# A change to a kernel

A Trainium2 kernel in raw Bass. Each change is traced through the code before it is run; then its result is given, and at the end why.

## The inputs

From the reference program:

~~~python
kernel_name = 'mk_early_fusion_d2_tok_img256_r4_02622d'
~~~

The reference program's inputs, by name, type and shape:

~~~text
x: float32 [8, 3, 64, 64]
txt: float32 [8, 77, 64]
L0_tok_ln1_g: float32 [192]
L0_tok_ln1_b: float32 [192]
L0_tok_W1: float32 [192, 64]
L0_tok_b1: float32 [64]
L0_tok_ln2_g: float32 [64]
L0_tok_ln2_b: float32 [64]
L0_tok_Wp1: float32 [64, 64]
L0_tok_bp1: float32 [64]
L0_tok_lnp_g: float32 [64]
L0_tok_lnp_b: float32 [64]
L0_tok_Wp2: float32 [64, 64]
L0_tok_bp2: float32 [64]
L0_attn_ln_g: float32 [64]
L0_attn_ln_b: float32 [64]
L0_attn_w_qkv: float32 [64, 768]
L0_attn_w_out: float32 [256, 64]
L0_attn_b_out: float32 [64]
L0_attn_res_kernel: float32 [8, 1, 33, 1]
L0_ffn_Wr: float32 [64, 8]
L0_ffn_br: float32 [8]
L0_ffn_ln_g: float32 [8, 64]
L0_ffn_ln_b: float32 [8, 64]
L0_ffn_W1: float32 [8, 64, 256]
L0_ffn_b1: float32 [8, 256]
L0_ffn_W2: float32 [8, 256, 64]
L0_ffn_b2: float32 [8, 64]
L1_attn_e: float32 [4, 512, 64]
L1_attn_p: float32 [512, 64]
L1_attn_ln_scale: float32 [64]
L1_attn_W_q: float32 [8, 64, 64]
L1_attn_W_k: float32 [8, 64, 64]
L1_attn_W_v: float32 [8, 64, 64]
L1_attn_W_o: float32 [64, 512]
L1_attn_gamma: float32 [1, 8, 1, 1]
L1_ffn_sW1: float32 [64, 64]
L1_ffn_sb1: float32 [64]
L1_ffn_sW2: float32 [64, 128]
L1_ffn_sb2: float32 [128]
L1_ffn_sW3: float32 [128, 64]
L1_ffn_sb3: float32 [64]
L1_ffn_eW1: float32 [4, 64, 128]
L1_ffn_eb1: float32 [4, 128]
L1_ffn_eW2: float32 [4, 128, 64]
L1_ffn_eb2: float32 [4, 64]
L1_ffn_eW3: float32 [4, 64, 64]
L1_ffn_eb3: float32 [4, 64]
L1_ffn_gW: float32 [64, 4]
L1_ffn_gb: float32 [4]
~~~

## The kernel

This version passes the check below. Parts that the changes do not touch are left out, as marked.

~~~python
from contextlib import ExitStack
import numpy as np
import concourse.bass as bass
from concourse import mybir
F32 = mybir.dt.float32
F32R = mybir.dt.float32r
ALU = mybir.AluOpType
ACT = mybir.ActivationFunctionType
AX = mybir.AxisListType
B = 8
D = 64
NI = 64
# ... lines 13 to 19 left out
NL = LM - ZL + 1
U = NI + NX + 1
UT = U // 2
KP = 96
UL = U + KP
H = 8
DH = 32
# ... lines 27 to 33 left out
TT = 90
NT = 3
SW = NL + DH
ITERS = 6
# ... lines 38 to 43 left out
SIG = 11.0 / 16.0
N_S = -3.5 * SIG
S_D = 27.0 / 32.0
# ... lines 47 to 77 left out
W_P1, W_P2, W_QKV, W_R, W_G, W_S1, W_S2, W_E1, W_Q, W_K, W_VT, W_OT, W_F1 = (
# ... lines 79 to 89 left out
def program(nc, xpatch, txt, w1, ln1, vec, mat, wide, const, taps, out):
    with ExitStack() as ctx:
# ... lines 92 to 94 left out
        def sem(name):
            if name not in sems:
                sems[name] = nc.alloc_semaphore(name=name)
            return sems[name]
# ... lines 99 to 102 left out
        PS = ctx.enter_context(nc.psum_tensor("PS", [128, 8, 512], F32))
        CO = sb("CO", [128, C_W])
        VE = sb("VE", [128, V_W])
        MA = sb("MA", [128, W_E1])
# ... lines 107 to 118 left out
        RC = sb("RC", [NL, 1])
        RCK = sb("RCK", [NL, 1])
        HT = sb("HT", [KP, B, NP])
# ... lines 122 to 125 left out
        HU = fs("HU", [KP, B, U])
        XL = fs("XL", [D, B, U])
        HX = fs("HX", [D, B, U])
        XAP = fs("XAP", [KP, B, UL])
        XC = fs("XC", [D, B, CW])
        AA = fs("AA", [128, B, H, SW])
# ... lines 132 to 144 left out
        def batches(eng, body):
            with eng.Fori(0, B // 2 - 1) as i:
                body(i, 0, True)
                body(i, 1, True)
            body(B // 2 - 1, 0, True)
            body(B // 2 - 1, 1, False)
        def warm(function):
            nc.scalar.activation(WU[:, :], CO[0:1, 0:1], function)
        def need(eng, *waits):
            for name, value in waits:
                eng.wait_ge(sem(name), value)
# ... lines 156 to 160 left out
        def ln_pe(pe, tag, src, ready, chunks, width, norms=1):
# ... lines 162 to 164 left out
            for c in range(chunks):
                o = c % 2 * D
                last = nc.tensor.matmul(PS[o:o + D, c // 2, 0:width], CO[0:KP, C_CEN:C_CEN + D], src(c),
# ... lines 168 to 189 left out
        def ln_act(act, tag, chunks, width, twice):
# ... lines 191 to 202 left out
            for n in range(len(twice)):
                for p in range(chunks // 2):
                    k = slice(2 * p * len(firsts), 2 * (p + 1) * len(firsts))
                    m = 2 * len(firsts)
                    nc.scalar.copy(LSW[0:size, n, k, :], LST[0:size, n, k].unsqueeze(2).broadcast_to([size, m, D])
# ... lines 208 to 226 left out
        def short_ln_pe(pe, tag, src, ready, chunks, width):
            pe.wait_ge(*ready)
            for c in range(chunks):
                o = c % 2 * D
                last = nc.tensor.matmul(PS[o:o + D, c // 2, 0:width], CO[0:KP, C_CEN:C_CEN + D], src(c),
# ... lines 232 to 261 left out
        S = ExitStack()
        def ts(name, shape, dt=F32):
            return S.enter_context(nc.sbuf_tensor(name, shape, dt))
# ... lines 265 to 271 left out
        TK = ts("TK", [KP, 512])
# ... lines 273 to 283 left out
        with nc.Block() as block:
# ... lines 285 to 298 left out
            def _(act):
                act.wait_ge(sem("patches"), 48)
                act.dma_start(WI[:, :], wide).then_inc(sem("wides"), 16)
                act.dma_start(MA[:, :], mat[:, 0:W_E1]).then_inc(sem("mats"), 16)
# ... lines 303 to 315 left out
                nc.scalar.mul(WVO[:, :, :], PS[:, 5, :].rearrange("p (h o) -> p h o", h=H),
                              VE[:, V_LS:V_LS + 1]).then_inc(sem("wvo"), 1)
                act.wait_ge(sem("pool_raw"), 2)
                nc.scalar.mul(XAP[0:D, :, U + 1:U + NL], XAP[0:D, :, U + 1:U + NL], 1.0 / GRP).then_inc(sem("pooled"), 1)
            @block.gpsimd
            def _(pool):
                for k, pad in enumerate((TK[D:KP, :], HU[D:KP, :, :], HU[0:D, :, U - 1:U], XC[:, :, :],
                                         XAP[D:KP, :, :], XAP[0:D, :, U - 1:U + 1], XAP[0:D, :, U + NL:UL],
                                         HT[0:D, :, N:NP], HT[D:KP, :, :], AA[D:128, :, :, :])):
# ... lines 325 to 336 left out
                for k, (y, w, n) in enumerate(((Y_S1, MA[:, W_S1:W_E1], Y_E1), (Y_E1, MB[:, 0:Y_F1 - Y_E1], Y_F1 - Y_E1),
# ... lines 338 to 349 left out
            def _(pe):
# ... lines 351 to 365 left out
                nc.tensor.matmul(PS[0:D, 3, :], MA[0:D, W_P1:W_P1 + D], TN[:, :], start=True, stop=True).then_inc(sem("tok2"), 1)
                short_ln_pe(pe, "tp", half_tk, (sem("tok2_b"), 1), 2, TS // 2)
                pe.wait_ge(sem("silu"), 1)
                nc.tensor.matmul(PS[0:D, 4, :], MA[0:D, W_P2:W_P2 + D], TN[:, :], start=True, stop=True).then_inc(sem("tok3"), 1)
# ... lines 370 to 383 left out
            def _(dve):
# ... lines 385 to 416 left out
                v.tensor_scalar(XAP[0:D, :, 0:U - 1], HX[:, :, 0:U - 1], VE[0:D, V_GA:V_GA + 1], VE[0:D, V_BA:V_BA + 1],
# ... lines 418 to 420 left out
                v.tensor_copy(XC[0:D, :, HALO:HALO + COPIES * NI].rearrange("p b (r n) -> p b r n", r=COPIES),
                              XAP[0:D, :, 0:NI].unsqueeze(2).broadcast_to([D, B, COPIES, NI])).then_inc(sem("seq_built"), 1)
                v.tensor_copy(XC[0:D, :, HALO + COPIES * NI:HALO + N], XAP[0:D, :, NI:NI + NX]).then_inc(sem("seq_built"), 1)
                dve.wait_ge(sem("seq_built"), 2)
                first = GRP - PAD % GRP
                v.tensor_reduce(XAP[0:D, :, U + 1:U + 2], XC[0:D, :, HALO:HALO + first], AX.X, ALU.add
                                ).then_inc(sem("pool_raw"), 1)
                v.tensor_reduce(XAP[0:D, :, U + 2:U + NL],
# ... lines 429 to 433 left out
                dve.wait_ge(sem("wides"), 16)
                v.tensor_scalar(NG[:, :], WI[:, X_GAM:X_GAM + H + 2], -1.0, None, ALU.mult)
                v.tensor_tensor(FB1[:, :], PS[:, 3, 0:2 * E0], WI[:, X_B1:X_B1 + 2 * E0], ALU.add).then_inc(sem("fb1"), 1)
        phase_over()
        S.close()
        S = ExitStack()
        QM = ts("QM", [128, 2, UL])
        KM = ts("KM", [128, 2, UL])
        VU = ts("VU", [128, 3, 2, H * DH])
        M3 = ts("M3", [NL, 2, 4])
        E3 = ts("E3", [NL, H, U])
        Z3 = ts("Z3", [NL, 4, H])
        P3 = ts("P3", [128, 2, H, NL])
        M1 = ts("M1", [UT, 2, 4, 2])
        E1_ = ts("E1_", [UT, H, 2, NL])
# ... lines 449 to 455 stand in the diff
        UU = ts("UU", [128, 2, H, DH])
        OC = ts("OC", [128, 2, N])
        QL = STD[:, :].rearrange("p (s j b n) -> p s j b n", s=3, j=4, b=2)
        DD = ts("DD", [NL, 2, 2, NL])
        EE = ts("EE", [NL, 2, H, NL])
        MX = ts("MX", [NL, 2, 4])
        ZZ = ts("ZZ", [NL, 2, 3, H])
        ZR = ts("ZR", [NL, 2, H])
        CX = ts("CX", [DH, 3])
        CT = ts("CT", [NL, 1])
        CG = ts("CG", [DH, DH])
        ON = ts("ON", [DH, NL])
        SL = ts("SL", [NL, 2 * DH - 1])
        WX = ts("WX", [128, 2, NL])
        SCORES, PROJ, PINV, TAIL = 0, 4, 4, 6
        SUMS, TOPS = 3, 1
        PADS = 6
        STEPS = 2 * ITERS
        heads4 = lambda x: x.rearrange("p (g n) -> p g n", g=4)
        by_row = lambda x: x.rearrange("p (k r) n -> p r k n", k=2)
        SMALL = slice(NL, SW)
        def upto(b, n, k):
            return b * n + k
        def bank(b, x):
            return x + 4 if b == 0 else x
        def quad(b, rows, width):
            return PS[0:rows, bank(b, 0):bank(b, 0) + 4, 0:width]
# ... lines 483 to 497 stand in the diff
                                                MA[0:KP, W_QKV + 512:W_QKV + 768], start=True, stop=True)
                    last.then_inc(sem("f_v"), 1)
                def scores3(b):
                    pe.wait_ge(sem("f_q"), upto(b, 1, 1))
                    pe.wait_ge(sem("f_k"), upto(b, 1, 1))
                    pe.wait_ge(sem("f_vu"), upto(b, 1, 1))
                    if b == 0:
                        pe.wait_ge(sem("n_qk"), B)
                    for hh in range(2):
                        for r in range(4):
                            rows = slice(32 * r, 32 * r + 32)
                            last = nc.tensor.matmul(PS[0:NL, bank(b, r), hh * U:(hh + 1) * U], QM[rows, hh, U:U + NL],
                                                    KM[rows, hh, 0:U], start=True, stop=True)
                    last.then_inc(sem("f_s3"), 1)
                def scores1(b):
                    pe.wait_ge(sem("f_e3"), upto(b, 1, 1))
                    for hh in range(2):
                        for t in range(2):
                            for r in range(4):
                                rows = slice(32 * r, 32 * r + 32)
                                c = (2 * hh + t) * NL
                                last = nc.tensor.matmul(PS[0:UT, bank(b, r), c:c + NL], QM[rows, hh, t * UT:(t + 1) * UT],
                                                        KM[rows, hh, U:U + NL], start=True, stop=True)
                    last.then_inc(sem("f_s1"), 1)
                def turn3(b):
                    pe.wait_ge(sem("f_sub1"), upto(b, 2, 2))
                    for t in range(2):
                        for h in range(H):
                            last = nc.tensor.transpose(PS[0:UT, bank(b, 2 * t + h // 4), h % 4 * NL:(h % 4 + 1) * NL],
                                                       E3[:, h, t * UT:(t + 1) * UT], ident[0:NL, 0:NL])
                        last.then_inc(sem("f_t3"), 1)
                def weigh(b):
                    pe.wait_ge(sem("f_p3"), upto(b, 2, 2))
                    for hh in range(2):
                        for t in range(2):
                            for r in range(4):
                                h = 4 * hh + r
                                last = nc.tensor.matmul(PS[32 * r:32 * r + 32, bank(b, 0), hh * NL:(hh + 1) * NL],
                                                        VU[:, b % 3, t, h * DH:(h + 1) * DH], P3[:, t, h, :],
                                                        start=t == 0, stop=t == 1, skip_group_check=True)
                    last.then_inc(sem("f_wt"), 1)
                def turn_weighed(b):
                    pe.wait_ge(sem("f_wx"), upto(b, 1, 1))
                    for hh in range(2):
                        last = nc.tensor.transpose(PS[0:NL, bank(b, 1), hh * 128:(hh + 1) * 128], WX[:, hh, :], ident)
                    last.then_inc(sem("f_w"), 1)
                def turn1(b):
                    pe.wait_ge(sem("f_p1"), upto(b, 1, 1))
                    pe.wait_ge(sem("f_w0"), upto(b, 1, 1))
                    for h in range(H):
                        for t in range(2):
                            c = h % 2 * U + t * UT
                            last = nc.tensor.transpose(PS[0:NL, h // 2, c:c + UT], P1[:, 2 * h + t, :], ident[0:UT, 0:UT])
                        if h % 4 == 3:
# ... lines 552 to 562 stand in the diff
                    for q in range(2):
                        c0 = NL if n and it == ITERS - 1 else 0
                        if n:
                            pe.wait_ge(sem("f_n"), upto(b, STEPS, 2 * it + q + 1))
                        elif it:
# ... lines 568 to 574 stand in the diff
                        last.then_inc(sem("f_m2" if n else "f_m1"), 1)
                def attend(b, hh):
                    if hh == 0:
                        pe.wait_ge(sem("f_u"), upto(b, 1, 1))
                        pe.wait_ge(sem("f_pt"), upto(b, 2, 2))
                        if b:
                            pe.wait_ge(sem("f_res"), upto(b - 1, 3, 3))
                    heads = [(32 * r, 4 * hh + r) for r in range(4)]
                    for c, h in heads:
                        nc.tensor.matmul(PS[c:c + 32, TAIL + hh, 0:COPIES * NI], UU[:, b % 2, h, :],
                                         PT[:, b % 2, h, 0:NI].unsqueeze(1).broadcast_to([128, COPIES, NI]),
                                         start=True, stop=False, skip_group_check=True)
                    for c, h in heads:
                        nc.tensor.matmul(PS[c:c + 32, TAIL + hh, COPIES * NI:N], UU[:, b % 2, h, :],
                                         PT[:, b % 2, h, NI:NI + NX], start=False, stop=False, skip_group_check=True)
                    for c, h in heads:
                        nc.tensor.matmul(PS[c:c + 32, TAIL + hh, 0:T0W], VU[:, b % 3, 0, h * DH:(h + 1) * DH],
                                         TP[:, h, 0:T0W], start=False, stop=False, skip_group_check=True)
                    for c, h in heads:
                        last = nc.tensor.matmul(PS[c:c + 32, TAIL + hh, T1C:N], VU[:, b % 3, 1, h * DH:(h + 1) * DH],
                                                TP[:, h, T0W:T0W + N - T1C], start=False, stop=True, skip_group_check=True)
                    last.then_inc(sem("f_o"), 1)
                def out_proj(b):
                    pe.wait_ge(sem("f_oo"), upto(b, 1, 1))
                    for hh in range(2):
# ... lines 600 to 607 stand in the diff
                        if b and k in BACK:
                            BACK[k](b - 1)
                        if b + 1 < B and k in FRONT:
# ... lines 611 to 616 stand in the diff
                    for j in range(2):
                        w = W_QKV + (2 * part + j) * 128
                        last = nc.tensor.matmul(PS[:, PROJ, j * 2 * KP:(j + 1) * 2 * KP].rearrange("p (b n) -> p b n", b=2),
                                                MA[0:KP, w:w + 128], XAP[:, 2 * p:2 * p + 2, U:UL], start=True, stop=True)
                    last.then_inc(sem("n_proj"), 1)
                def scores(i):
                    pe.wait_ge(sem("n_qk"), 2 * (i // 2) + 2)
                    if i:
                        pe.wait_ge(sem("n_sub"), i)
                        pe.wait_ge(sem("n_half"), i)
                    for h in range(H):
                        r, hh = h % 4, h // 4
                        rows = slice(32 * r, 32 * r + 32)
                        last = nc.tensor.matmul(PS[0:KP, SCORES + r, hh * KP:(hh + 1) * KP], QL[rows, i // 2 % 3, hh, i % 2, :],
                                                QL[rows, i // 2 % 3, 2 + hh, i % 2, :], start=True, stop=True)
                    last.then_inc(sem("n_score"), 1)
                def sums(i):
                    pe.wait_ge(sem("n_a"), i + 1)
                    for h in range(H):
                        c = i * H + h
                        last = nc.tensor.matmul(PS[KP:128, SUMS, c // DH * NL:(c // DH + 1) * NL],
# ... lines 638 to 644 stand in the diff
                for i in range(B):
                    scores(i)
                    if i + 1 < B // 2:
                        proj(i + 1, 0)
                    if i >= 2:
                        sums(i - 2)
                    if i in ALONG:
                        ALONG[i](0)
                    if i + 1 < B // 2:
                        proj(i + 1, 1)
                sums(B - 2)
                sums(B - 1)
                weigh(0)
                pe.wait_ge(sem("n_diag"), 1)
                pe.wait_ge(sem("n_ones"), 1)
                pe.wait_ge(sem("n_sub"), B)
                pe.wait_ge(sem("n_half"), B)
                nc.tensor.matmul(PS[0:NL, TOPS, 0:DH], ON[:, :], CG[:, :], start=True, stop=True).then_inc(sem("n_tops"), 1)
                turn_weighed(0)
                start(0)
                pe.wait_ge(sem("n_rck"), 1)
                turn1(0)
                for b in range(B):
                    body(b)
                attend(B - 1, 0)
                attend(B - 1, 1)
                out_proj(B - 1)
            @block.scalar
            def _(act):
                def query(b):
                    act.wait_ge(sem("f_pq"), upto(b, 1, 1))
                    nc.scalar.mul(QM[:, :, :], PS[:, bank(b, 1), 0:2 * UL].rearrange("p (j n) -> p j n", j=2), SC
                                  ).then_inc(sem("f_q"), 1)
                def exps3(b):
                    act.wait_ge(sem("f_m3"), upto(b, 1, 1))
                    for h in range(H):
                        r, hh = h % 4, h // 4
                        last = nc.scalar.activation(E3[:, h, :], PS[0:NL, bank(b, r), hh * U:(hh + 1) * U], ACT.Exp,
                                                    bias=M3[:, hh, r:r + 1], accum_out=Z3[:, 1, h:h + 1])
                    last.then_inc(sem("f_e3"), 1)
                def exps1(b):
                    act.wait_ge(sem("f_sub1"), upto(b, 2, 2))
                    nc.scalar.activation(E1_[:, :, :, :], E1_[:, :, :, :], ACT.Exp).then_inc(sem("f_e1"), 1)
                def turned3(b):
                    for t in range(2):
                        act.wait_ge(sem("f_t3"), upto(b, 2, t + 1))
                        src = PS[0:UT, bank(b, 2 * t):bank(b, 2 * t) + 2, 0:4 * NL]
                        dst = P3[0:UT, t, :, :].rearrange("p (k g) n -> p k (g n)", k=2)
                        nc.scalar.mul(dst, src, CO[0:UT, C_KW + t:C_KW + t + 1]).then_inc(sem("f_p3"), 1)
                def turned1(b):
                    for s in range(2):
                        act.wait_ge(sem("f_t1"), upto(b, 2, s + 1))
                        nc.scalar.copy(PT[0:NL, b % 2, 4 * s:4 * s + 4, :].rearrange("p (k g) n -> p k (g n)", k=2),
                                       PS[0:NL, 2 * s:2 * s + 2, 0:2 * U]).then_inc(sem("f_pt"), 1)
                def attended(b):
                    act.wait_ge(sem("f_o"), upto(b, 2, 2))
                    if b:
                        act.wait_ge(sem("f_out"), upto(b - 1, 1, 1))
                    nc.scalar.copy(OC[:, :, :], PS[:, TAIL:TAIL + 2, 0:N]).then_inc(sem("f_oo"), 1)
                def weighed(b):
# ... lines 705 to 719 stand in the diff
                            if it:
# ... lines 721 to 735 stand in the diff
                    if p == 3:
                        act.wait_ge(sem("n_score"), 2)
                    dst = QL[:, p % 3, 2 * part:2 * part + 2, :, :]
                    if part:
                        nc.scalar.copy(dst, src).then_inc(sem("n_qk"), 1)
                    else:
                        nc.scalar.mul(dst, src, SC).then_inc(sem("n_qk"), 1)
                def halved(i):
                    act.wait_ge(sem("n_max"), i + 1)
                    if i >= 2:
                        act.wait_ge(sem("n_a"), i - 1)
                    for h in (0, 1, 4, 5):
                        r, hh = h % 4, h // 4
                        last = nc.scalar.activation(EE[:, i % 2, h, :], PS[0:NL, SCORES + r, hh * KP:hh * KP + NL], ACT.Exp,
                                                    bias=MX[:, hh, r:r + 1], accum_out=ZZ[:, i % 2, 0, h:h + 1])
                    last.then_inc(sem("n_half"), 1)
                    act.wait_ge(sem("n_sub"), i + 1)
                    nc.scalar.activation(EE[:, i % 2, :, :].rearrange("p (k r) n -> p k r n", k=2)[:, :, 2:4, :],
                                         DD[:, :, :, :], ACT.Exp).then_inc(sem("n_exp"), 1)
                ALONG = {0: query, 4: exps3, 6: exps1, 7: turned3}
                warm(ACT.Exp)
                copied(0, 0)
                copied(0, 1)
                for i in range(B):
                    if i + 1 < B // 2:
                        copied(i + 1, 0)
                    halved(i)
                    if i == 7:
                        act.wait_ge(sem("n_pad"), PADS)
                    if i in ALONG:
                        ALONG[i](0)
# ... lines 767 to 776 stand in the diff
                def normal1(b):
                    pool.wait_ge(sem("f_z1"), upto(b, 3, 3))
                    pool.wait_ge(sem("f_e10"), upto(b, 1, 1))
                    if b:
                        pool.wait_ge(sem("f_t1"), upto(b - 1, 2, 2))
                    nc.gpsimd.tensor_tensor(P1[:, :, :], E1_[:, :, :, :].rearrange("p h t n -> p (h t) n"),
                                            Z1[:, 2, :].unsqueeze(2).broadcast_to([UT, 2 * H, NL]),
                                            ALU.mult).then_inc(sem("f_p1"), 1)
                def body(b):
                    for it in range(ITERS):
                        c0 = NL if it == ITERS - 1 else 0
                        for q in range(2):
                            pool.wait_ge(sem("f_sa"), upto(b, STEPS, 2 * it + q + 1))
                            pool.wait_ge(sem("f_n"), upto(b, STEPS, 2 * it + q + 1))
                            nc.gpsimd.tensor_tensor(TD[:, 4 * q:4 * q + 4, c0:SW], SA[:, 4 * q:4 * q + 4, c0:SW],
                                                    NN[0:NL, 4 * q:4 * q + 4, c0:SW], ALU.subtract).then_inc(sem("f_td"), 1)
                        if b + 1 < B and it == 4:
                            normal1(b + 1)
                def normalised(i):
                    pool.wait_ge(sem("n_zr"), i + 1)
                    pool.wait_ge(sem("n_e0"), i + 1)
                    nc.gpsimd.tensor_tensor(AA[0:NL, i, :, 0:NL], EE[:, i % 2, :, :],
                                            ZR[:, i % 2, :].unsqueeze(2).broadcast_to([NL, H, NL]),
                                            ALU.mult).then_inc(sem("n_a"), 1)
                nc.gpsimd.memset(VU[D:128, :, :, :], 0.0).then_inc(sem("n_pad"), 1)
                pool.wait_ge(sem("n_pad"), 1)
                nc.gpsimd.memset(SL[:, :], 0.0).then_inc(sem("n_slide"), 1)
# ... lines 804 to 810 stand in the diff
                            pool.wait_ge(sem("n_a"), i)
                        else:
                            pool.wait_ge(sem("n_slide"), 2)
                        nc.gpsimd.memset(pads[i], 0.0).then_inc(sem("n_pad"), 1)
                        pool.wait_ge(sem("n_pad"), i + 2)
                    normalised(i)
                normal1(0)
                for b in range(B):
                    body(b)
            @block.vector
            def _(dve):
                v = nc.vector
                def key(b):
                    dve.wait_ge(sem("f_pk"), upto(b, 1, 1))
                    v.tensor_copy(KM[:, :, :], PS[:, bank(b, 2), 0:2 * UL].rearrange("p (j n) -> p j n", j=2)
                                  ).then_inc(sem("f_k"), 1)
                def value(b):
# ... lines 828 to 830 left out
                    v.tensor_copy(VU[0:UT, b % 3, :, :], PS[0:UT, bank(b, 3), :].rearrange("p (t n) -> p t n", t=2)
                                  ).then_inc(sem("f_vu"), 1)
                def top3(b):
# ... lines 834 to 840 left out
                def top1(b):
# ... lines 842 to 844 left out
                def shift1(b):
# ... lines 846 to 850 left out
                def total3(b):
# ... lines 852 to 859 left out
                def inverse3(b):
# ... lines 861 to 865 left out
                def total1(b):
# ... lines 867 to 876 left out
                    v.tensor_scalar(e1[:, :, 0], e1[:, :, 0], ROOT, None, ALU.mult).then_inc(sem("f_e10"), 1)
                def small(b):
                    dve.wait_ge(sem("f_w"), upto(b, 1, 1))
                    dve.wait_ge(sem("f_r3"), upto(b, 1, 1))
                    v.tensor_tensor(AA[0:NL, b, :, SMALL], PS[0:NL, bank(b, 1), 0:H * DH].rearrange("p (g n) -> p g n", g=H),
                                    Z3[:, 2, :].unsqueeze(2).broadcast_to([NL, H, DH]), ALU.mult).then_inc(sem("f_w0"), 1)
                def residual(b):
                    flat = lambda x: x.rearrange("p a n -> p (a n)")
                    own = slice(b, b + 1)
                    dve.wait_ge(sem("f_out"), upto(b, 1, 1))
                    v.tensor_tensor(flat(HT[0:D, own, 0:COPIES * NI]).rearrange("p (r n) -> p r n", r=COPIES),
                                    PS[0:D, TAIL, 0:COPIES * NI].rearrange("p (r n) -> p r n", r=COPIES),
                                    flat(HX[:, own, 0:NI]).unsqueeze(1).broadcast_to([D, COPIES, NI]), ALU.add
                                    ).then_inc(sem("f_res"), 1)
                    v.tensor_tensor(flat(HT[0:D, own, COPIES * NI:N]), PS[0:D, TAIL, COPIES * NI:N], flat(HX[:, own, NI:NI + NX]),
                                    ALU.add).then_inc(sem("f_res"), 1)
# ... lines 893 to 899 stand in the diff
                        c0 = NL if it == ITERS - 1 else 0
                        for n in range(2):
                            for q in range(2):
# ... lines 903 to 915 stand in the diff
                            k = 2 * it + n
                            if b and k == 9:
                                residual(b - 1)
                            if b + 1 < B:
                                for work in FRONT.get(k, ()):
                                    work(b + 1)
                score = PS[0:NL, SCORES:SCORES + 4, 0:2 * KP].rearrange("p r (k n) -> p r k n", k=2)[:, :, :, 0:NL]
                def shifted(i):
                    dve.wait_ge(sem("n_score"), i + 1)
                    v.tensor_reduce(MX[:, :, :].rearrange("p k r -> p r k"), score, AX.X, ALU.max, negate=True
                                    ).then_inc(sem("n_max"), 1)
                    dve.wait_ge(sem("n_max"), i + 1)
                    if i:
                        dve.wait_ge(sem("n_exp"), i)
                    v.tensor_tensor(DD[:, :, :, :].rearrange("p k r n -> p r k n"), score[:, 2:4, :, :],
                                    MX[:, :, 2:4].rearrange("p k r -> p r k").unsqueeze(3).broadcast_to([NL, 2, 2, NL]),
# ... lines 932 to 950 left out
                ALONG = {0: (key,), 1: (value,), 3: (top3,), 5: (top1,), 6: (shift1, total3)}
                shifted(0)
                for i in range(B):
# ... lines 954 to 956 left out
                    for work in ALONG.get(i, ()):
                        work(0)
                inverse3(0)
                total1(0)
                inverse1(0)
                sums = PS[KP:128, SUMS, 0:B * H // DH * NL].rearrange("p (g n) -> p g n", n=NL)
# ... lines 963 to 974 left out
                v.reciprocal(RC[:, :], CT[:, :]).then_inc(sem("n_rc"), 1)
                dve.wait_ge(sem("n_rc"), 1)
                v.tensor_scalar(RCK[:, :], RC[:, :], SIG, None, ALU.mult).then_inc(sem("n_rck"), 1)
                for b in range(B):
                    body(b)
# ... lines 980 to 987 left out
        WT = sb("WT", [128, B, NP], F32R)
# ... lines 989 to 1005 left out
        def router_act(act, tag, n, gates):
# ... lines 1007 to 1012 left out
            for q in range(5):
                w = min(5, B * NT - 5 * q) * TT
                nc.scalar.copy(WT[0:n, :, :].rearrange("p b n -> p (b n)")[:, 5 * TT * q:5 * TT * q + w],
                               PS[0:n, 1 + q, 0:w]).then_inc(sem(tag + "_wt"), 1)
        def router_dve(dve, tag, bias, n, gates):
# ... lines 1018 to 1054 left out
            for q in range(5):
                dve.wait_ge(sem(tag + "_wt"), q + 1)
                w = min(5, K - 5 * q) * TT
                part = WT[:, :, :].rearrange("p b n -> p (b n)")[:, 5 * TT * q:5 * TT * q + w]
                v.tensor_tensor(part[32:32 + n, :], PS[0:n, 1 + q, 0:w], part[0:n, :], ALU.subtract)
# ... lines 1060 to 1075 left out
        with nc.Block() as block:
            @block.tensor
            def _(pe):
                ln_pe(pe, "b", lambda c: chunk(HT, c, KP), (s_load, 16), NCH, CH, norms=2)
                router_pe(pe, "r", MA[0:D, W_R:W_R + E0], E0, sem("b_done"))
# ... lines 1081 to 1100 left out
        S = ExitStack()
# ... lines 1102 to 1172 left out
        S = ExitStack()
# ... lines 1174 to 1183 left out
        with nc.Block() as block:
            @block.tensor
            def _(pe):
# ... lines 1187 to 1191 left out
                ln_pe(pe, "c", lambda c: chunk(HT, c, KP), (sem("halves_in"), NCH), NCH, CH)
            @block.gpsimd
            def _(pool):
                for k, (rows, value) in enumerate(((XK[:, :].bitcast(F32), 0.0), (KA[D:128, :, :, :], 0.25))):
                    nc.gpsimd.memset(rows, value).then_inc(sem("c_fill"), 1)
                    pool.wait_ge(sem("c_fill"), k + 1)
            @block.scalar
            def _(act):
                ln_act(act, "c", NCH, CH, [True])
                for c in range(NCH):
                    act.wait_ge(sem("c_done"), c + 1)
                    nc.scalar.copy(chunk(XM, c), chunk(XN, c)).then_inc(sem("c_high"), 1)
# ... lines 1204 to 1215 left out
        UN = H + 1
        PAIRS = H // 2
        VT0, VT1, VLAST = PAIRS, PAIRS + 1, PAIRS + 2
        with nc.Block() as block:
# ... lines 1220 to 1241 left out
            def _(pe):
# ... lines 1243 to 1247 left out
                def norms(i, o, p):
                    bank = 7 * (o % 2)
                    if p == 0:
                        need(pe, ("d_res", atb("d_res", i, o, 1, -1)))
                    for t in range(2):
                        c = NP + t * H + 2 * p
                        nc.tensor.matmul(PS[:, bank, c:c + 2], SQ[:, p, t * 128:(t + 1) * 128], CO[:, C_NS:C_NS + 2],
                                         start=True, stop=True)
                    for h in (2 * p, 2 * p + 1):
                        r, c = h % 4, NP + 2 * H + h // 4
                        last = nc.tensor.matmul(PS[32 * r:32 * r + 32, bank, c:c + 1],
# ... lines 1259 to 1283 left out
                def scores(i, o, u):
# ... lines 1285 to 1287 left out
                    for t in range(2):
                        bank = 1 + (2 * UN * a + 2 * u + t) % 4
                        need(pe, ("d_cl", atb("d_cl", i, o, 2 * UN, 2 * u + t - 3)))
                        if u < H:
                            last = nc.tensor.matmul(PS[:, bank, 0:NP], KA[:, a, u, t * 128:(t + 1) * 128],
                                                    QR[:, a, u, :], start=True, stop=True)
                        else:
                            for r in range(4):
                                last = nc.tensor.matmul(PS[32 * r:32 * r + 32, bank, 0:NP],
# ... lines 1297 to 1299 left out
                def body(i, o, ahead):
                    for u in range(UN):
                        if u + 2 < UN:
                            scores(i, o, u + 2)
                        elif ahead:
                            scores(i, o + 1, u + 2 - UN)
                        need(pe, ("d_e", atb("d_e", i, o, UN, u + 1)))
                        if u == 0:
                            need(pe, ("d_res", atb("d_res", i, o, 1, -1)), ("d_vm", atb("d_vm", i, o, 4, 4)))
                        for t in range(2):
                            last = nc.tensor.matmul(PS[t * D:(t + 1) * D, 7 * o, 0:NP],
                                                    VM[:, o, t, u * D:(u + 1) * D] if u < H else VR[:, o, t, :],
                                                    EX[:, u % 3, t, :], start=u == 0, stop=u == UN - 1)
                        last.then_inc(sem("d_pv"), 1)
                        if ahead:
                            front(i, o + 1, u)
# ... lines 1316 to 1320 left out
                batches(pe, body)
            @block.scalar
            def _(act):
                def front(i, o, s):
# ... lines 1325 to 1331 left out
                    for k in range(2):
                        half = PS[k * D:(k + 1) * D, 5, 0:NP]
                        last = nc.scalar.mul(QR[0:D, a, 2 * s + k, :], half, -2.0)
# ... lines 1335 to 1344 left out
                def body(i, o, ahead):
                    for u in range(UN):
                        if u + 1 < UN:
                            exps(i, o, u + 1)
                        elif ahead:
                            exps(i, o + 1, 0)
                        if ahead:
                            front(i, o + 1, u)
# ... lines 1353 to 1356 left out
                batches(act, body)
            @block.vector
            def _(dve):
# ... lines 1360 to 1378 left out
                def clamp(i, o, u):
# ... lines 1380 to 1382 left out
                    for t in range(2):
                        bank = 1 + (2 * UN * a + 2 * u + t) % 4
# ... lines 1385 to 1387 left out
                        v.tensor_scalar(CL[:, u % 3, t, :], PS[:, bank, 0:NP], K2[:, a, c:c + 1], 0.0, ALU.add, ALU.max
                                        ).then_inc(sem("d_cl"), 1)
                def body(i, o, ahead):
                    for u in range(UN):
                        if u + 2 < UN:
                            clamp(i, o, u + 2)
                        elif ahead:
                            clamp(i, o + 1, u + 2 - UN)
                        if ahead:
                            front(i, o + 1, u)
                    need(dve, ("d_pv", atb("d_pv", i, o, UN, UN)))
                    mine = HT[0:D, bass.ds(i * 2 + o, 1), 0:N].rearrange("p a n -> p (a n)")
                    v.tensor_tensor(mine, PS[0:D, 7 * o, 0:N], mine, ALU.add).then_inc(sem("d_half"), 1)
                    need(dve, ("d_half", atb("d_half", i, o, 1, 1)))
                    v.tensor_tensor(mine, PS[D:128, 7 * o, 0:N], mine, ALU.add).then_inc(sem("d_res"), 1)
# ... lines 1403 to 1407 left out
                batches(dve, body)
# ... lines 1409 to 1411 left out
        with nc.Block() as block:
            @block.tensor
            def _(pe):
                ln_pe(pe, "d", lambda c: chunk(HT, c, KP), (s_load, 16), NCH, CH)
                router_pe(pe, "g", MA[0:D, W_G:W_G + E1], E1, sem("d_done"))
# ... lines 1417 to 1429 left out
        S = ExitStack()
        H1 = ts("H1", [128, E1, NP])
        S1 = ts("S1", [KP, NP])
# ... lines 1433 to 1437 left out
        HF = ts("HF", [KP, NP])
        OS = ts("OS", [TT, NT, D])
        with nc.Block() as block:
# ... lines 1441 to 1452 left out
            def _(pool):
                for k, pad in enumerate((S1[D:KP, :], HF[D:KP, :])):
# ... lines 1455 to 1463 left out
            def _(pe):
                def first_layer(i, o):
                    x = XM[:, bass.ds(i + o, 1), :].rearrange("p a n -> p (a n)")
                    need(pe, ("g_h1", nxt(i, o, 4, 0)))
                    for bank, y, m in ((0, Y_E1, 128), (1, Y_E1 + 128, 128), (2, Y_E1 + 256, 128),
                                       (3, Y_E1 + 384, 128), (4, Y_S1, D)):
                        if bank == 3:
                            need(pe, ("g_s2", nxt(i, o, 1, 0)), ("g_os", at(i, 1, 0)))
                        for k, w in enumerate((WH, WL)):
                            last = nc.tensor.matmul(PS[0:m, bank, 0:NP], w[:, y:y + m], x, start=k == 0, stop=k == 1)
                        last.then_inc(sem("g_l1"), 1)
                def second_layer(i, o):
                    need(pe, ("g_s1", nxt(i, o, 1, 1)))
                    nc.tensor.matmul(PS[:, 4, 0:NP], MA[0:KP, W_S2:W_S2 + 128], S1[:, :], start=True, stop=True
# ... lines 1478 to 1495 left out
                def output(i, ahead):
# ... lines 1497 to 1499 left out
                    for t in range(NT):
# ... lines 1501 to 1504 left out
                        last = nc.tensor.matmul(fin, HF[:, tok], ident[0:KP, 0:D], start=False, stop=True)
# ... lines 1506 to 1518 left out
            def _(act):
# ... lines 1520 to 1536 left out
                def gates(i):
                    for q in range(2):
                        need(act, ("g_gate", at(i, 2, q + 1)), ("g_yg", at(i, 2, 0)))
                        nc.scalar.copy(GB[:, q, :], PS[:, 7, 0:NP]).then_inc(sem("g_gb"), 1)
# ... lines 1541 to 1632 left out
~~~

## The check

Each version is built for the chip and then run in the instruction-level simulator with its race detector on. The run must end, and the outputs must be finite and agree with the reference within bounds. A version can fail by a data race, a semaphore race, a deadlock, NaN or inf, wrong values, a read of memory that it has not written, or a refusal by the build. The simulator fills memory that was never written with NaN and refuses most reads of bytes that still belong to an earlier tile. The race detector takes semaphore waits and drains, with what follows from them, as order. Queue order serves between TensorE's matmuls and transposes, except in the row-tile case below; on another engine it does not order a compute instruction's write after an earlier compute instruction's read, whatever the distance. It also counts as data races, when nothing orders them, two engines on one PSUM bank and 32-partition quadrant, reads included; two matmuls from different row tiles of one tiling mode into one bank and quadrant; and two Pool instructions in which different Q7 cores both read or both write the same 16 partitions, the cores being counted from each operand's start partition. A wait on an engine's compute instruction covers its earlier compute instructions. Most reads of SBUF or PSUM bytes last written under another tensor's name are refused, padding included.

## Change 1, to the kernel above

~~~diff
--- before.py
+++ after.py
@@ -449,7 +449,7 @@
         P1 = ts("P1", [UT, 2 * H, NL])
         Z1 = ts("Z1", [UT, 3, 2 * H])
         PT = ts("PT", [128, 2, H, U])
-        ST = ts("ST", [128, H, SW])
+        ST = ts("ST", [128, 2, H, SW])
         NN = ts("NN", [128, H, SW])
         STD = ts("STD", [128, 3 * 8 * KP])
         SA, TD = (STD[0:NL, k * H * SW:(k + 1) * H * SW].rearrange("p (h n) -> p h n", h=H) for k in range(2))
@@ -483,15 +483,18 @@
         with nc.Block() as block:
             @block.tensor
             def _(pe):
-                def project(b):
+                def project(b, part):
                     if b:
                         pe.wait_ge(sem("f_pt"), upto(b - 1, 2, 2))
-                    for j in range(4):
-                        last = nc.tensor.matmul(PS[:, bank(b, 1 + j // 2), (j % 2) * UL:(j % 2 + 1) * UL],
-                                                MA[0:KP, W_QKV + j * 128:W_QKV + (j + 1) * 128], XAP[:, b, :],
-                                                start=True, stop=True)
-                        if j % 2:
-                            last.then_inc(sem("f_pk" if j == 3 else "f_pq"), 1)
+                    for j in range(2):
+                        w = W_QKV + (2 * part + j) * 128
+                        last = nc.tensor.matmul(PS[:, bank(b, 1 + part), j * UL:(j + 1) * UL],
+                                                MA[0:KP, w:w + 128], XAP[:, b, :], start=True, stop=True)
+                    last.then_inc(sem("f_pk" if part else "f_pq"), 1)
+                def project_q(b):
+                    project(b, 0)
+                def project_k(b):
+                    project(b, 1)
                 def values(b):
                     for t in range(2):
                         last = nc.tensor.matmul(PS[0:UT, bank(b, 3), t * 256:(t + 1) * 256], XAP[:, b, t * UT:(t + 1) * UT],
@@ -552,11 +555,11 @@
                             last.then_inc(sem("f_t1"), 1)
                 def start(b):
                     pe.wait_ge(sem("f_w0"), upto(b, 1, 1))
+                    if b > 1:
+                        pe.wait_ge(sem("f_res"), upto(b - 2, 3, 3))
                     for q in range(2):
-                        if b:
-                            pe.wait_ge(sem("f_st"), upto(b - 1, STEPS, STEPS - 1 + q))
                         for h in range(4 * q, 4 * q + 4):
-                            last = nc.tensor.matmul(PS[0:NL, PINV + q, h % 4 * SW:(h % 4 + 1) * SW],
+                            last = nc.tensor.matmul(PS[0:NL, TAIL + q, h % 4 * SW:(h % 4 + 1) * SW],
                                                     AA[:, b, h, 0:NL], AA[:, b, h, :], start=True, stop=True)
                         last.then_inc(sem("f_m0"), 1)
                 def step(b, it, n):
@@ -568,7 +571,9 @@
                             pe.wait_ge(sem("f_st"), upto(b, STEPS, 2 * it - 1 + q))
                         else:
                             pe.wait_ge(sem("f_y0"), upto(b, 2, q + 1))
-                        x = NN if n else ST
+                            if b:
+                                pe.wait_ge(sem("f_st"), upto(b - 1, STEPS, STEPS - 1 + q))
+                        x = NN if n else ST[:, b % 2, :, :]
                         for h in range(4 * q, 4 * q + 4):
                             last = nc.tensor.matmul(PS[0:NL, PINV + q, h % 4 * SW + c0:(h % 4 + 1) * SW],
                                                     x[:, h, 0:NL], x[:, h, c0:SW], start=True, stop=True)
@@ -600,8 +605,8 @@
                         last = nc.tensor.matmul(PS[hh * D:(hh + 1) * D, TAIL, 0:N], WI[:, X_WO + hh * D:X_WO + (hh + 1) * D],
                                                 OC[:, hh, :], start=True, stop=True)
                     last.then_inc(sem("f_out"), 1)
-                FRONT = {0: project, 1: values, 2: scores3, 4: scores1, 7: turn3, 9: weigh, 10: turn_weighed, 11: turn1}
-                BACK = {3: lambda b: attend(b, 0), 5: lambda b: attend(b, 1), 8: out_proj}
+                FRONT = {0: project_q, 1: project_k, 2: values, 3: scores3, 5: scores1, 7: turn3, 9: weigh, 10: turn_weighed}
+                BACK = {4: lambda b: attend(b, 0), 6: lambda b: attend(b, 1), 8: out_proj}
                 def body(b):
                     for k in range(STEPS):
                         step(b, k // 2, k % 2)
@@ -611,6 +616,7 @@
                             FRONT[k](b + 1)
                     if b + 1 < B:
                         start(b + 1)
+                        turn1(b + 1)
                 def proj(p, part):
                     if 2 * p + part:
                         pe.wait_ge(sem("n_qk"), 2 * p + part)
@@ -638,7 +644,10 @@
                                                 SL[:, DH - 1 - c % DH:2 * DH - 1 - c % DH], AA[0:NL, i, h, 0:NL],
                                                 start=c == 0, stop=c == B * H - 1, skip_group_check=True)
                     last.then_inc(sem("n_sums"), 1)
-                ALONG = {0: project, 1: values, 3: scores3, 5: scores1, 7: turn3}
+                def project_both(b):
+                    project(b, 0)
+                    project(b, 1)
+                ALONG = {0: project_both, 1: values, 3: scores3, 5: scores1, 7: turn3}
                 proj(0, 0)
                 proj(0, 1)
                 pe.wait_ge(sem("n_slide"), 2)
@@ -705,15 +714,19 @@
                     act.wait_ge(sem("f_wt"), upto(b, 1, 1))
                     nc.scalar.copy(WX[:, :, :], PS[:, bank(b, 0), 0:2 * NL].rearrange("p (k n) -> p k n", k=2)
                                    ).then_inc(sem("f_wx"), 1)
-                FRONT = {0: query, 2: exps3, 6: exps1, 8: turned3, 9: weighed, 11: turned1}
-                def body(b):
-                    if b:
-                        act.wait_ge(sem("f_u"), upto(b - 1, 1, 1))
+                FRONT = {0: query, 3: exps3, 6: exps1, 8: turned3, 9: weighed}
+                def opened(b):
+                    if b > 1:
+                        act.wait_ge(sem("f_u"), upto(b - 2, 1, 1))
                     for q in range(2):
                         act.wait_ge(sem("f_m0"), upto(b, 2, q + 1))
-                        both = heads4(PS[0:NL, PINV + q, 0:4 * SW])
-                        nc.scalar.mul(ST[0:NL, 4 * q:4 * q + 4, 0:NL], both[:, :, 0:NL], RCK[:, 0:1])
-                        nc.scalar.copy(ST[0:NL, 4 * q:4 * q + 4, SMALL], both[:, :, SMALL]).then_inc(sem("f_y0"), 1)
+                        both = heads4(PS[0:NL, TAIL + q, 0:4 * SW])
+                        nc.scalar.mul(ST[0:NL, b % 2, 4 * q:4 * q + 4, 0:NL], both[:, :, 0:NL], RCK[:, 0:1])
+                        nc.scalar.copy(ST[0:NL, b % 2, 4 * q:4 * q + 4, SMALL], both[:, :, SMALL]).then_inc(sem("f_y0"), 1)
+                def closed(b):
+                    act.wait_ge(sem("f_st"), upto(b, STEPS, STEPS))
+                    nc.scalar.mul(UU[0:NL, b % 2, :, :], ST[0:NL, b % 2, :, SMALL], RC[:, 0:1]).then_inc(sem("f_u"), 1)
+                def body(b):
                     for it in range(ITERS):
                         c0 = NL if it == ITERS - 1 else 0
                         for q in range(2):
@@ -721,15 +734,20 @@
                                 act.wait_ge(sem("f_st"), upto(b, STEPS, 2 * it - 1 + q))
                             else:
                                 act.wait_ge(sem("f_y0"), upto(b, 2, q + 1))
-                            nc.scalar.mul(SA[:, 4 * q:4 * q + 4, c0:SW], ST[0:NL, 4 * q:4 * q + 4, c0:SW], S_D
+                                if b:
+                                    act.wait_ge(sem("f_td"), upto(b - 1, STEPS, STEPS - 1 + q))
+                            nc.scalar.mul(SA[:, 4 * q:4 * q + 4, c0:SW], ST[0:NL, b % 2, 4 * q:4 * q + 4, c0:SW], S_D
                                           ).then_inc(sem("f_sa"), 1)
+                        if b and it == 0:
+                            closed(b - 1)
                         for k in (2 * it, 2 * it + 1):
-                            if b and k == 6:
+                            if b and k == 7:
                                 attended(b - 1)
                             if b + 1 < B and k in FRONT:
                                 FRONT[k](b + 1)
-                    act.wait_ge(sem("f_st"), upto(b, STEPS, STEPS))
-                    nc.scalar.mul(UU[0:NL, b % 2, :, :], ST[0:NL, :, SMALL], RC[:, 0:1]).then_inc(sem("f_u"), 1)
+                    if b + 1 < B:
+                        opened(b + 1)
+                        turned1(b + 1)
                 def copied(p, part):
                     act.wait_ge(sem("n_proj"), 2 * p + part + 1)
                     src = PS[:, PROJ, 0:4 * KP].rearrange("p (j b n) -> p j b n", j=2, b=2)
@@ -767,10 +785,12 @@
                     if i + 1 < B // 2:
                         copied(i + 1, 1)
                 weighed(0)
+                act.wait_ge(sem("n_rck"), 1)
+                opened(0)
                 turned1(0)
-                act.wait_ge(sem("n_rck"), 1)
                 for b in range(B):
                     body(b)
+                closed(B - 1)
                 attended(B - 1)
             @block.gpsimd
             def _(pool):
@@ -804,7 +824,7 @@
                 pool.wait_ge(sem("n_slide"), 1)
                 nc.gpsimd.tensor_copy(SL[:, DH - 1:DH], CO[0:NL, C_DV:C_DV + 1]).then_inc(sem("n_slide"), 1)
                 nc.gpsimd.memset(ON[:, :], 1.0).then_inc(sem("n_ones"), 1)
-                pads = [P3[D:128, :, :, :], ST[D:128, :, :], NN[D:128, :, :], PT[D:128, :, :, :], UU[D:128, :, :, :]]
+                pads = [P3[D:128, :, :, :], ST[D:128, :, :, :], NN[D:128, :, :], PT[D:128, :, :, :], UU[D:128, :, :, :]]
                 for i in range(B):
                     if i < PADS - 1:
                         if i:
@@ -893,7 +913,7 @@
                     dve.wait_ge(sem("f_res"), upto(b, 3, 2))
                     v.tensor_tensor(flat(HT[0:D, own, 0:N]), PS[D:128, TAIL, 0:N], flat(HT[0:D, own, 0:N]), ALU.add
                                     ).then_inc(sem("f_res"), 1)
-                FRONT = {0: (key,), 1: (value,), 2: (top3,), 4: (total3,), 5: (top1, inverse3), 6: (shift1,), 7: (total1,),
+                FRONT = {1: (key,), 2: (value,), 3: (top3,), 5: (total3, top1), 6: (shift1, inverse3), 7: (total1,),
                          8: (inverse1,), 10: (small,)}
                 def body(b):
                     for it in range(ITERS):
@@ -903,13 +923,13 @@
                                 own = slice(4 * q, 4 * q + 4)
                                 if n == 0:
                                     dve.wait_ge(sem("f_m1"), upto(b, STEPS, 2 * it + q + 1))
-                                    v.scalar_tensor_tensor(out=NN[0:NL, own, :], in0=ST[0:NL, own, :], scalar=N_S,
+                                    v.scalar_tensor_tensor(out=NN[0:NL, own, :], in0=ST[0:NL, b % 2, own, :], scalar=N_S,
                                                            in1=heads4(PS[0:NL, PINV + q, 0:4 * SW]),
                                                            op0=ALU.mult, op1=ALU.add).then_inc(sem("f_n"), 1)
                                 else:
                                     dve.wait_ge(sem("f_m2"), upto(b, STEPS, 2 * it + q + 1))
                                     dve.wait_ge(sem("f_td"), upto(b, STEPS, 2 * it + q + 1))
-                                    v.scalar_tensor_tensor(out=ST[0:NL, own, c0:SW],
+                                    v.scalar_tensor_tensor(out=ST[0:NL, b % 2, own, c0:SW],
                                                            in0=heads4(PS[0:NL, PINV + q, 0:4 * SW])[:, :, c0:SW],
                                                            scalar=S_M, in1=TD[:, own, c0:SW],
                                                            op0=ALU.mult, op1=ALU.add).then_inc(sem("f_st"), 1)
~~~

### Trace

**Step 1. The hunks.**
- ST becomes `[128, 2, H, SW]`, indexed by `b % 2`.
- PE `project` splits into a q part (bank(b,1), `f_pq`) and a k part (bank(b,2), `f_pk`).
- PE `start` writes TAIL banks 6/7 instead of PINV 4/5. It drops its `f_st` wait and gains `f_res` of b-2.
- PE `step` gains the `f_st` wait of b-1 at it=0, n=0, and reads `ST[:, b % 2, :, :]`.
- PE FRONT/BACK are retimed, `turn1(b + 1)` follows `start(b + 1)`, and ALONG uses `project_both`.
- Act: `opened` and `closed` leave `body`. SA's first trip waits on `f_td`. `attended` moves to k=7, and `turned1` follows `opened`.
- The Act prologue waits `n_rck`, then runs opened(0), turned1(0).
- The Pool pad covers both ST slots.
- DVE FRONT is retimed, and `inverse3` now follows `shift1`.

**Step 2. ST: written before read, under which slot?** `pads` memsets `ST[D:128, :, :, :]`, both slots. Act passes `n_pad` >= PADS at i == 7, before opened(0), so rows D..NL are not raced. `opened` fills columns 0:NL and SMALL = NL:SW, hence the whole row range 0:NL of its slot, before `f_y0`. PE reads `x[:, h, 0:NL]` over 128 rows after `f_y0`. The operand shape `[128, H, SW]` is unchanged. Growth is H*SW*4 bytes per partition, around 3 KB; the total cannot be formed from the printed lines.

**Step 3. Does opened(b+1) overwrite a live slot?** Take b=2, opened(3), slot 1, last held by batch 1. It waits `f_u` >= upto(1,1,1) = 2, so closed(1) has finished reading. closed(1) waited `f_st` >= 24, which orders DVE's last write. DVE had waited `f_m1` and `f_m2`, which order PE's ST reads. DVE also waited `f_td`, and Pool had waited `f_sa`, which covers Act's own earlier SA reads. opened(1) uses the fresh slot 1; opened(0) the fresh slot 0.

**Step 4. TAIL banks 6 and 7.** In body(2): step(2,0,0) waits both `f_y0` of batch 2, so opened(2) has read banks 6/7. attend(1,0) at k=4 then writes bank 6, attend(1,1) at k=6 bank 7. attended(1) reads both, out_proj(1) waits `f_oo` and writes bank 6, and residual(1) reads bank 6 at k=9. start(3) waits `f_res` >= upto(1,3,3) = 6, all three increments of residual(1). Bank 7's reader is ordered by `f_oo` earlier on PE. start(1) has no `f_res` wait, but the only earlier TAIL reader after start(0) is opened(0), which step(0,0,0) waited for through `f_y0`.

For start(0), banks 6/7 held batch 0's quad. turned3(0) is the late reader there; weigh(0) waited `f_p3` = 2. The older value and score readers lie behind `f_vu`, `f_e3` and `f_sub1`.

**Step 5. PINV.** With start gone from banks 4/5, can step(b,0,0) meet DVE still reading batch b-1? `pe.wait_ge(sem("f_st"), upto(b - 1, STEPS, STEPS - 1 + q))` gives 11 for q=0 and 12 for q=1 at b=1: exactly the last read of each bank. At b=0, bank 4's reader weighed(0) is behind `f_wx` and bank 5's reader small(0) behind `f_w0`, both waited by PE.

**Step 6. SA, TD, NN.** SA at b, it=0 no longer follows `f_st` of b-1. The new wait `f_td` >= (b-1)*12 + 11 + q names Pool's it=5 read of that half. TD's next write waits `f_n` of batch b, a DVE increment after every DVE read of TD in b-1. NN's next write follows DVE's own waits on `f_m2` and `f_td` of b-1. SA at batch 0 reuses QL's bytes; `f_m0` follows all QL score matmuls on PE.

**Step 7. Banks 0..3 with the new order.** turn1(b+1) waits `f_p1` and `f_w0`. Earlier PE waits on `f_p3` (weigh) and `f_wx` (turn_weighed) cover turned3 and weighed; small is `f_w0`. Each project part of the next batch waits `f_pt`, so turned1 has left those banks. project_q writes bank 1 and project_k bank 2, while query reads bank 1 only. scores3 waits `f_q`, `f_k`, `f_vu`. scores1 waits `f_e3`, whose Act side waited DVE's `f_m3`, ordering top3. turn1(0) follows `n_rck`, after the SUMS and TOPS reads.

**Step 8. PT, UU, QM, KM.** turned1(b+1) writes the PT slot of b-1; Act waited `f_o` of b-1 in attended at k=7. closed(b-1) overwrites the UU slot of b-3, whose attend was likewise waited. QM and KM are rewritten after `f_pq`/`f_pk`, PE increments that follow the previous scores1.

**Step 9. Is there a cycle?** In body(b):
- PE k=0 project_q, Act k=0 query; PE k=1 project_k, DVE k=1 key; PE and DVE k=2 value.
- PE k=3 scores3, DVE k=3 top3, Act k=3 exps3. Act has already issued SA for it=1, so Pool's TD and DVE's k=3 update can run.
- PE k=4 attend needs `f_u`, from closed(b-1) at it=0. That needs `f_st` of b-1 only, so it ends.
- PE k=5 scores1 needs exps3; DVE k=5 total3, then top1. DVE k=6 shift1, Act k=6 exps1, PE k=7 turn3, DVE k=7 total1.
- Act k=7 attended needs PE k=6; Act k=8 turned3; PE k=8 out_proj; DVE k=8 inverse1 releases Pool's normal1 at it=4; PE k=9 weigh, Act k=9 weighed; PE and DVE k=10.

The end is start, opened, turn1, turned1, and step(b+1) comes only after start, opened and turn1. For b=7, closed(7) precedes attended(7), and attend(7) needs `f_u`, `f_pt` and residual(6), all available.

**Step 10. Does inverse3 after shift1 lose an order?** turn3 waits only `f_sub1`. Could inverse3 alter E3? Its body is left out. The batch 0 sequence, unchanged, runs shift1 and total3 at i=6 and inverse3 after the loop, while turn3(0) runs at i=7. So `f_sub1` never covered inverse3 there. small waits `f_r3` explicitly. The waits of `value` (828-830) are unseen; attend of the VU slot's old batch finishes a body earlier, and residual of it precedes on DVE.

**Step 11. Weighing.** No fault was found. The riskiest new access is start(b) writing TAIL around attend and residual. `pe.wait_ge(sem("f_res"), upto(b - 2, 3, 3))` closes one side and step's `f_y0` wait the other. Remaining doubt lies in the hidden DVE helpers and the unsummed SBUF space. The forecast is a pass.

Verdict before the run: it passes the check (chance of passing: 87 in 100).

### Result

The version passed the check. It also gave the right result on a Trainium2 chip.

## Why change 1 passed

A near version failed with a data race:

~~~text
RaceCondition: Single-core race (core 0)
WRITE(STD) without proper synchronization with prior op READ(STD) which is Pool instruction #59, but this WRITE is only synchronized with Pool instructions through #58.
Prior Instruction I-3228 :  PL TensorTensor wait:S[f_n]>=11 out=[dt.float32@STD_set+1075:[[2304, 91], [123, 4], [1, 32]]] in=[dt.float32@STD_set+91:[[2304, 91], [123, 4], [1, 32]], dt.float32@NN_set+91:[[984, 91], [123, 4], [1, 32]]] op=AluOpType.subtract  update:S[f_td]++1
[cut]
~~~

From that version to this one:

~~~diff
--- before.py
+++ after.py
@@ -735,4 +735,6 @@
                             else:
                                 act.wait_ge(sem("f_y0"), upto(b, 2, q + 1))
+                                if b:
+                                    act.wait_ge(sem("f_td"), upto(b - 1, STEPS, STEPS - 1 + q))
                             nc.scalar.mul(SA[:, 4 * q:4 * q + 4, c0:SW], ST[0:NL, b % 2, 4 * q:4 * q + 4, c0:SW], S_D
                                           ).then_inc(sem("f_sa"), 1)
~~~

The easiest place to break was SA's reuse between batches. In the kernel before the change, Act ended each batch with a wait on `f_st` at STEPS before the UU multiply. DVE raises `f_st` after its own `f_td` wait, so Pool's last SA reads were ordered before the next batch's SA writes.

The change moves that wait into `closed(b - 1)`, after both first-trip SA multiplies. It also moves `start` to TAIL, and `f_y0` no longer implies the previous batch's end. The line that restores the order is `act.wait_ge(sem("f_td"), upto(b - 1, STEPS, STEPS - 1 + q))`.

The near version lacks exactly that. Its message shows Pool's subtract with `wait:S[f_n]>=11` reading `STD_set+91`: batch 0, it=5, q=0, starting at column NL. The cut message does not print the write; it is likely Act's batch 1, it=0, q=0 multiply into SA. Pool's order reached only #58, while the read is #59. For that pair the new wait asks for 11, the count that this subtract supplies.

The rule, from the check and the message, is that a write after another engine's read needs semaphore order. The waits on `f_u` in `opened`, on `f_res` in `start` and on `f_st` in `step` close the new reuses of ST's slots, TAIL and PINV.

The trace in hindsight. The forecast was right, by the right cause: step 6 named the new `f_td` wait and its target, Pool's it=5 read. For b=1 the values are 11 and 12.

Step 2 is false in "around 3 KB": `H*SW*4` is 8 × 123 × 4 = 3,936 bytes, with SW read from the message's step between heads, `[123, 4]`.

Steps 7, 9 and 10 rested partly on left-out DVE helpers (`top3`, `inverse1`, `inverse3`, `value`). Step 10 argued for `inverse3` from the batch 0 order and small's wait on `f_r3`; the pass shows no race found there. The result also settles the open SBUF space doubt: the build fitted.

To carry over. When a wait at the end of a batch is moved later to overlap batches, list every buffer whose reuse it ordered through other engines, and check that each next write is still ordered after the last read, as by a wait on the last reader's count or on a later compute instruction of that engine.
